# Second-phase constants loaded during the first phase, and the first softmax's normalisation divided between the vector and GpSimd engines

A Trainium2 kernel in raw Bass, reviewed for correctness before it was run.

## The reference

~~~python
import numpy as np
import jax
import jax.numpy as jnp
def _softmax(x, axis=-1):
    return jax.nn.softmax(x, axis=axis)
def _gelu(x):
    return jax.nn.gelu(x, approximate=True)
def _silu(x):
    return jax.nn.silu(x)
def _sigmoid(x):
    return jax.nn.sigmoid(x)
def _layernorm(x, axis=-1, eps=1e-05):
    m = jnp.mean(x, axis=axis, keepdims=True)
    v = jnp.var(x, axis=axis, keepdims=True)
    return (x - m) / jnp.sqrt(v + eps)
def _scatter_add(tgt, idx, src, axis=0):
    return tgt.at[idx].add(src)
def _segment_sum(src, seg, n):
    return jax.ops.segment_sum(src, seg, n)
kernel_name = 'mk_xattn_ffn_d1_seqx_r8_e82345'
def setup_inputs(seed: int=0):
    np.random.seed(seed)
    _w = jnp.asarray
    def _rec_inputs():
        import jax
        import jax.numpy as jnp
        _rk = jax.random.key(seed)
        x = -0.0002928 + 1 * jax.random.normal(jax.random.fold_in(_rk, 1), (32, 128, 128), jnp.float32)
        _lenS = 128 - jax.random.randint(jax.random.fold_in(_rk, 7), (32,), 0, max(1, 128 // 4) + 1, jnp.int32)
        _lenS2 = 128 - jax.random.randint(jax.random.fold_in(_rk, 8), (32,), 0, max(1, 128 // 4) + 1, jnp.int32)
        _ctx_1024P = jax.random.normal(jax.random.fold_in(_rk, 11), (32, 16, 128), jnp.float32)
        _ctx_1024c = jax.random.dirichlet(jax.random.fold_in(_rk, 511), 0.3 * jnp.ones((16,), jnp.float32), (32, 128))
        _ctx_1024t = jnp.einsum('bsk,bkd->bsd', _ctx_1024c, _ctx_1024P)
        _ctx_1024t = _ctx_1024t * jax.lax.rsqrt(jnp.mean(jnp.square(_ctx_1024t)) + 1e-12) * 0.953939
        ctx_1024 = 2.81802e-05 + 1.00001 * (_ctx_1024t + 0.3 * jax.random.normal(jax.random.fold_in(_rk, 611), (32, 128, 128), jnp.float32))
        _validS = jnp.arange(128)[None, :] < _lenS[:, None]
        _validS2 = jnp.arange(128)[None, :] < _lenS2[:, None]
        _causal = jnp.tril(jnp.ones((128, 128), dtype=bool))
        mask_BxS2_bk0 = jnp.logical_not(jnp.broadcast_to(_validS2[:, :], (32, 128)))
        return (x, ctx_1024, mask_BxS2_bk0)
    x, ctx_1024, mask_BxS2_bk0 = _rec_inputs()
    def _L0_xattn_setup():
        import jax, jax.numpy as jnp
        import numpy as np
        NUM_HEADS, NUM_KV, HEAD_DIM, WIDTH = (4, 1, 32, 128)
        MASK_FILL = -2.3819763e+38
        def _apply_rope(x, positions, max_wavelength=10000.0):
            d = x.shape[-1]
            freq_exp = 2.0 / d * jnp.arange(d // 2, dtype=jnp.float32)
            timescale = max_wavelength ** freq_exp
            radians = positions[..., None].astype(jnp.float32) / timescale
            radians = radians[..., None, :]
            sin, cos = (jnp.sin(radians), jnp.cos(radians))
            x1, x2 = jnp.split(x, 2, axis=-1)
            out = jnp.concatenate([x1 * cos - x2 * sin, x2 * cos + x1 * sin], axis=-1)
            return out.astype(x.dtype)
        def _rmsnorm(x, scale):
            var = jnp.mean(jnp.square(x.astype(jnp.float32)), axis=-1, keepdims=True)
            normed = x * jax.lax.rsqrt(var + 1e-06)
            return (normed * (1 + scale)).astype(x.dtype)
        key = jax.random.key(seed)
        ks = jax.random.split(key, 7)
        B, T, S = (8, 64, 256)
        return {'x': jax.random.normal(ks[0], (B, T, WIDTH), jnp.float32), 'mem_seq': jax.random.normal(ks[1], (B, S, WIDTH), jnp.float32), 'mem_mask': jax.random.randint(ks[2], (B, S), 0, 2).astype(bool), 'rms_scale': jax.random.normal(ks[3], (WIDTH,), jnp.float32) * 0.02, 'q_w': jax.random.normal(ks[4], (NUM_HEADS, WIDTH, HEAD_DIM), jnp.float32) / np.sqrt(WIDTH), 'kv_w': jax.random.normal(ks[5], (2, NUM_KV, WIDTH, HEAD_DIM), jnp.float32) / np.sqrt(WIDTH), 'out_w': jax.random.normal(ks[6], (NUM_HEADS, HEAD_DIM, WIDTH), jnp.float32) / np.sqrt(NUM_HEADS * HEAD_DIM)}
    _L0_xattn_all = _L0_xattn_setup()
    _L0_xattn_in = {k: v for k, v in _L0_xattn_all.items() if k in ('rms_scale', 'q_w', 'kv_w', 'out_w')}
    del _L0_xattn_all
    def _L0_ffn_setup():
        import jax, jax.numpy as jnp
        import numpy as np
        S, B, D, H, E, K, F = (128, 4, 128, 16, 8, 2, 512)
        def _ln(x, g, b, eps=1e-05):
            mu = jnp.mean(x, axis=-1, keepdims=True)
            var = jnp.mean((x - mu) ** 2, axis=-1, keepdims=True)
            return (x - mu) * jax.lax.rsqrt(var + eps) * g + b
        key = jax.random.key(seed)
        ks = jax.random.split(key, 8)
        s = 0.02
        return {'src': jax.random.normal(ks[0], (S, B, D), jnp.float32), 'in_proj_w': jax.random.normal(ks[1], (3 * D, D), jnp.float32) * s, 'in_proj_b': jnp.zeros((3 * D,), jnp.float32), 'out_w': jax.random.normal(ks[2], (D, D), jnp.float32) * s, 'out_b': jnp.zeros((D,), jnp.float32), 'gate_w': jax.random.normal(ks[3], (E, D), jnp.float32) * s, 'gate_b': jnp.zeros((E,), jnp.float32), 'w1': jax.random.normal(ks[4], (E, F, D), jnp.float32) * s, 'b1': jnp.zeros((E, F), jnp.float32), 'w2': jax.random.normal(ks[5], (E, D, F), jnp.float32) * s, 'b2': jnp.zeros((E, D), jnp.float32), 'ln1_g': jnp.ones((D,), jnp.float32), 'ln1_b': jnp.zeros((D,), jnp.float32), 'ln2_g': jnp.ones((D,), jnp.float32), 'ln2_b': jnp.zeros((D,), jnp.float32)}
    _L0_ffn_all = _L0_ffn_setup()
    _L0_ffn_in = {k: v for k, v in _L0_ffn_all.items() if k in ('in_proj_w', 'in_proj_b', 'out_w', 'out_b', 'gate_w', 'gate_b', 'w1', 'b1', 'w2', 'b2', 'ln1_g', 'ln1_b', 'ln2_g', 'ln2_b')}
    del _L0_ffn_all
    return {'x': x, 'ctx_1024': ctx_1024, 'mask_BxS2_bk0': mask_BxS2_bk0, 'L0_xattn_rms_scale': _L0_xattn_in['rms_scale'], 'L0_xattn_q_w': _L0_xattn_in['q_w'], 'L0_xattn_kv_w': _L0_xattn_in['kv_w'], 'L0_xattn_out_w': _L0_xattn_in['out_w'], 'L0_ffn_in_proj_w': _L0_ffn_in['in_proj_w'], 'L0_ffn_in_proj_b': _L0_ffn_in['in_proj_b'], 'L0_ffn_out_w': _L0_ffn_in['out_w'], 'L0_ffn_out_b': _L0_ffn_in['out_b'], 'L0_ffn_gate_w': _L0_ffn_in['gate_w'], 'L0_ffn_gate_b': _L0_ffn_in['gate_b'], 'L0_ffn_w1': _L0_ffn_in['w1'], 'L0_ffn_b1': _L0_ffn_in['b1'], 'L0_ffn_w2': _L0_ffn_in['w2'], 'L0_ffn_b2': _L0_ffn_in['b2'], 'L0_ffn_ln1_g': _L0_ffn_in['ln1_g'], 'L0_ffn_ln1_b': _L0_ffn_in['ln1_b'], 'L0_ffn_ln2_g': _L0_ffn_in['ln2_g'], 'L0_ffn_ln2_b': _L0_ffn_in['ln2_b']}
def reference(x, ctx_1024, mask_BxS2_bk0, L0_xattn_rms_scale, L0_xattn_q_w, L0_xattn_kv_w, L0_xattn_out_w, L0_ffn_in_proj_w, L0_ffn_in_proj_b, L0_ffn_out_w, L0_ffn_out_b, L0_ffn_gate_w, L0_ffn_gate_b, L0_ffn_w1, L0_ffn_b1, L0_ffn_w2, L0_ffn_b2, L0_ffn_ln1_g, L0_ffn_ln1_b, L0_ffn_ln2_g, L0_ffn_ln2_b):
    import jax
    import jax.numpy as jnp
    def _L0_xattn_ref(x, mem_seq, mem_mask, rms_scale, q_w, kv_w, out_w):
        import jax, jax.numpy as jnp
        import numpy as np
        NUM_HEADS, NUM_KV, HEAD_DIM, WIDTH = (4, 1, 32, 128)
        MASK_FILL = -2.3819763e+38
        def _apply_rope(x, positions, max_wavelength=10000.0):
            d = x.shape[-1]
            freq_exp = 2.0 / d * jnp.arange(d // 2, dtype=jnp.float32)
            timescale = max_wavelength ** freq_exp
            radians = positions[..., None].astype(jnp.float32) / timescale
            radians = radians[..., None, :]
            sin, cos = (jnp.sin(radians), jnp.cos(radians))
            x1, x2 = jnp.split(x, 2, axis=-1)
            out = jnp.concatenate([x1 * cos - x2 * sin, x2 * cos + x1 * sin], axis=-1)
            return out.astype(x.dtype)
        def _rmsnorm(x, scale):
            var = jnp.mean(jnp.square(x.astype(jnp.float32)), axis=-1, keepdims=True)
            normed = x * jax.lax.rsqrt(var + 1e-06)
            return (normed * (1 + scale)).astype(x.dtype)
        B, S, _ = mem_seq.shape
        T = x.shape[1]
        G = NUM_HEADS // NUM_KV
        xn = _rmsnorm(x, rms_scale)
        mn = _rmsnorm(mem_seq, rms_scale)
        q = jnp.einsum('BTD,NDH->BTNH', xn, q_w)
        kv = jnp.einsum('BSD,cKDH->cBSKH', mn, kv_w)
        k, v = (kv[0], kv[1])
        q_pos = jnp.broadcast_to(jnp.arange(S, T + S), (B, T))
        k_pos = jnp.broadcast_to(jnp.arange(S), (B, S))
        q = _apply_rope(q, q_pos) * HEAD_DIM ** (-0.5)
        k = _apply_rope(k, k_pos)
        q = q.reshape(B, T, NUM_KV, G, HEAD_DIM)
        logits = jnp.einsum('BTKGH,BSKH->BKGTS', q, k, preferred_element_type=jnp.float32)
        masked = jnp.where(mem_mask[:, None, None, None, :], logits, MASK_FILL)
        probs = jax.nn.softmax(masked, axis=-1).astype(x.dtype)
        enc = jnp.einsum('BKGTS,BSKH->BTKGH', probs, v).reshape(B, T, NUM_HEADS, HEAD_DIM)
        return jnp.einsum('BTNH,NHD->BTD', enc, out_w)
    def _L0_ffn_ref(src, in_proj_w, in_proj_b, out_w, out_b, gate_w, gate_b, w1, b1, w2, b2, ln1_g, ln1_b, ln2_g, ln2_b):
        import jax, jax.numpy as jnp
        import numpy as np
        S, B, D, H, E, K, F = (128, 4, 128, 16, 8, 2, 512)
        def _ln(x, g, b, eps=1e-05):
            mu = jnp.mean(x, axis=-1, keepdims=True)
            var = jnp.mean((x - mu) ** 2, axis=-1, keepdims=True)
            return (x - mu) * jax.lax.rsqrt(var + eps) * g + b
        s_len, bsz, d = src.shape
        dh = d // H
        qkv = src @ in_proj_w.T + in_proj_b
        q, k, v = jnp.split(qkv, 3, axis=-1)
        q = q.reshape(s_len, bsz, H, dh)
        k = k.reshape(s_len, bsz, H, dh)
        v = v.reshape(s_len, bsz, H, dh)
        scale = dh ** (-0.5)
        scores = jnp.einsum('sbhd,tbhd->bhst', q, k) * scale
        attn = jax.nn.softmax(scores, axis=-1)
        ctx = jnp.einsum('bhst,tbhd->sbhd', attn, v).reshape(s_len, bsz, d)
        attn_out = ctx @ out_w.T + out_b
        x = _ln(src + attn_out, ln1_g, ln1_b)
        tok = x.reshape(-1, d)
        n_tok = tok.shape[0]
        logits = tok @ gate_w.T + gate_b
        probs = jax.nn.softmax(logits, axis=-1)
        topv, topi = jax.lax.top_k(probs, K)
        topv = topv / jnp.sum(topv, axis=-1, keepdims=True)
        combine = jnp.zeros_like(probs).at[jnp.arange(n_tok)[:, None], topi].set(topv)
        moe_out = jnp.zeros_like(tok)
        for e in range(E):
            h = jax.nn.relu(tok @ w1[e].T + b1[e]) @ w2[e].T + b2[e]
            moe_out = moe_out + combine[:, e:e + 1] * h
        moe_out = moe_out.reshape(s_len, bsz, d)
        return _ln(x + moe_out, ln2_g, ln2_b)
    x = x + _L0_xattn_ref(_layernorm(x, axis=-1), ctx_1024, mask_BxS2_bk0, L0_xattn_rms_scale, L0_xattn_q_w, L0_xattn_kv_w, L0_xattn_out_w)
    x = x + _L0_ffn_ref(_layernorm(x, axis=-1), L0_ffn_in_proj_w, L0_ffn_in_proj_b, L0_ffn_out_w, L0_ffn_out_b, L0_ffn_gate_w, L0_ffn_gate_b, L0_ffn_w1, L0_ffn_b1, L0_ffn_w2, L0_ffn_b2, L0_ffn_ln1_g, L0_ffn_ln1_b, L0_ffn_ln2_g, L0_ffn_ln2_b)
    return x
_drawn_inputs = setup_inputs
def setup_inputs(seed=0):
    import zlib
    import numpy as np
    out = dict(_drawn_inputs(seed))
    spreads = {'L0_ffn_in_proj_b': (0.0, 0.617),
     'L0_ffn_out_b': (0.0, 0.269),
     'L0_ffn_gate_b': (0.0, 0.288),
     'L0_ffn_b1': (0.0, 0.8),
     'L0_ffn_b2': (0.0, 0.276),
     'L0_ffn_ln1_g': (1.0, 0.2),
     'L0_ffn_ln1_b': (0.0, 0.1),
     'L0_ffn_ln2_g': (1.0, 0.2),
     'L0_ffn_ln2_b': (0.0, 0.1)}
    factors = {'L0_xattn_rms_scale': 4.29,
     'L0_ffn_in_proj_w': 8.0,
     'L0_ffn_out_w': 4.713,
     'L0_ffn_w1': 2.806}
    for name, (base, spread) in spreads.items():
        noise = np.random.default_rng([zlib.crc32(name.encode()), seed]).standard_normal(out[name].shape)
        drawn = base * np.exp(spread * noise) if base else spread * noise
        out[name] = jnp.asarray(drawn.astype(out[name].dtype))
    for name, factor in factors.items():
        out[name] = (out[name] * factor).astype(out[name].dtype)
    return out
~~~

## The kernel before

This version passed the check below.

Parts that the change does not touch are left out, as marked.

~~~python
from contextlib import ExitStack
import numpy as np
import concourse.bass as bass
from concourse import mybir
F32 = mybir.dt.float32
F32R = mybir.dt.float32r
BF16 = mybir.dt.bfloat16
U8 = mybir.dt.uint8
U32 = mybir.dt.uint32
ALU = mybir.AluOpType
ACT = mybir.ActivationFunctionType
AX_X = mybir.AxisListType.X
P = 128
D = 128
S = 32
T = 128
NH, HD = 4, 32
FH, FD = 16, 8
QUAD = 4
E, F, FC = 8, 512, 4
ROUTE = 17
GB = 4
NG = S // GB
CT = 16
NC = T // CT
TOK = 512
NQ = CT // 4
FILL = 2.3819763e38
EPS_LN, EPS_RMS = 1e-5, 1e-6
# ... lines 30 to 36 left out
def build(nc, a, out):
    with ExitStack() as whole:
        def sb(name, shape, dt=F32, ctx=whole):
            return ctx.enter_context(nc.sbuf_tensor(name, shape, dt))
        def sem(name):
            return whole.enter_context(nc.semaphore(name))
        dram_res = nc.dram_tensor("residuals", [S, T, 2, D], F32, kind="Internal").ap()
        ident = sb("ident", [P, P])
        q_all = sb("q_all", [P, T, S])
        k_all = sb("k_all", [P, T, S])
        src_all = sb("src_all", [P, T, S])
        w1_hi = sb("w1_hi", [P, E * F], F32R)
        w1_lo = sb("w1_lo", [P, E * F], F32R)
        w2_t = sb("w2_t", [P, E * FC, D])
        proj_t = sb("proj_t", [P, 4, P])
        vec = sb("vec", [P, V_ROWS])
        q_bias = sb("q_bias", [P, 1])
        sel_bf = sb("sel_bf", [3 * E, E, P], BF16)
        ident_bf = sb("ident_bf", [P, P], BF16)
        held = sb("held", [P, 8])
        neg_half = sb("neg_half", [P, 8])
        psum = [whole.enter_context(nc.psum_tensor(f"bank{i}", [P, TOK], F32)) for i in range(4)]
        ps_s = whole.enter_context(nc.psum_tensor("bank_s", [P, 4, TOK], F32))
        block_a(nc, a, sem, psum, ps_s, locals())
        block_b(nc, a, out, sem, psum, ps_s, locals())
def block_a(nc, a, sem, psum, ps_s, m):
    sel_bf, ident_bf = m["sel_bf"], m["ident_bf"]
    held = m["held"]
    ident, q_all, k_all, src_all = m["ident"], m["q_all"], m["k_all"], m["src_all"]
    w1_hi, w1_lo, w2_t, proj_t, vec = m["w1_hi"], m["w1_lo"], m["w2_t"], m["proj_t"], m["vec"]
    q_bias, neg_half, dram_res = m["q_bias"], m["neg_half"], m["dram_res"]
    f0, f1, f2, r0 = psum
    with ExitStack() as ctx:
        def sb(name, shape, dt=F32):
            return ctx.enter_context(nc.sbuf_tensor(name, shape, dt))
        x_all = sb("x_all", [P, S, D])
# ... lines 73 to 75 left out
        proj_rows = sb("proj_rows", [P, 4, P])
        wq_raw = sb("wq_raw", [P, NH, HD])
        kv_raw = sb("kv_raw", [P, 2, HD])
        wo_x = sb("wo_x", [P, D])
        rms1 = sb("rms1", [P, 1])
        wq = sb("wq", [P, NH, HD])
        wq_sw = sb("wq_sw", [P, NH, 2, HD // 2])
        wk = sb("wk", [P, NH, HD])
# ... lines 84 to 103 left out
        v_tok = sb("v_tok", [P, 2, GB, HD])
        neg_max = sb("neg_max", [P, NH, GB])
        row_sum = sb("row_sum", [P, NH, GB])
        row_rec = sb("row_rec", [P, NH, GB])
        probs = sb("probs", [P, NH, GB, T])
        probs_t = sb("probs_t", [P, NH, GB, T])
        enc_t = sb("enc_t", [P, TOK])
        x1 = sb("x1", [P, 2, GB, 2, D])
        sel_f = x1[0:3 * E, 1].rearrange("p b two d -> p (b two) d")
        stats1 = sb("stats1", [P, GB, 6])
        mv1 = sb("mv1", [P, GB, 2])
        var1 = sb("var1", [P, GB])
        rstd1 = sb("rstd1", [P, GB])
        src_t = sb("src_t", [P, TOK])
        ld_x = [sem(f"ld_x{i}") for i in range(2)]
        ld_w = [sem(f"ld_w{i}") for i in range(5)]
        vec_ps, vec_sb = sem("vec_ps"), sem("vec_sb")
        small_w = sem("small_w")
        small_a = sem("small_a")
        w_ps, w_hi_sb, w_lo_sb = sem("w_ps"), sem("w_hi_sb"), sem("w_lo_sb")
        in_stats, in_mv, in_var, in_rstd = sem("in_stats"), sem("in_mv"), sem("in_var"), sem("in_rstd")
        xn_sb, mn_sb = sem("xn_sb"), sem("mn_sb")
        xt_ps, mt_ps, xt_sb, mt_sb = sem("xt_ps"), sem("mt_ps"), sem("xt_sb"), sem("mt_sb")
        fq_ps, fqs_ps, fk_ps, fks_ps, fv_ps = (sem(n) for n in ("fq_ps", "fqs_ps", "fk_ps", "fks_ps", "fv_ps"))
        mask_rdy = sem("mask_rdy")
        rq, rk = sem("rq"), sem("rk")
        q_rdy, k_rdy, v_sb = sem("q_rdy"), sem("k_rdy"), sem("v_sb")
        sc_ps, max_sb, exp_sb, rec_sb, prob_sb = (sem(n) for n in ("sc_ps", "max_sb", "exp_sb", "rec_sb", "prob_sb"))
        pt_ps, pt_sb = sem("pt_ps"), sem("pt_sb")
        enc_ps, enc_sb, op_ps, x1_sb = sem("enc_ps"), sem("enc_sb"), sem("op_ps"), sem("x1_sb")
        st1, mv1_s, var1_s, rstd1_s, src_sb = (sem(n) for n in ("st1", "mv1_s", "var1_s", "rstd1_s", "src_sb"))
        stored = [sem(f"stored{i}") for i in range(2)]
        srct_ps, srct_sb, bq_ps, bq_sb, bk_ps, bk_sb = (
            sem(n) for n in ("srct_ps", "srct_sb", "bq_ps", "bq_sb", "bk_ps", "bk_sb"))
        w1_rows = q_all[:, :, :].rearrange("p a b -> p (a b)").rearrange("p (n d) -> p n d", d=D)
        w2_rows = k_all[:, :, :].rearrange("p a b -> p (a b)").rearrange("p (e f) -> p e f", e=E)
        res_g = dram_res.rearrange("(g b) t two d -> g t b two d", b=GB)
        x_g = a["x"].rearrange("(g b) t d -> g t b d", b=GB)
        c_g = a["ctx"].rearrange("(g b) t d -> g t b d", b=GB)
        def seqs(tile, g):
            return tile[:, bass.ts(g, GB), :]
        def ts_of(tile, g):
            return tile[:, :, bass.ts(g, GB)].rearrange("p t s -> p s t")
        block = ctx.enter_context(nc.Block())
        @block.sync
        def _(sp):
            def load(g):
                sp.dma_start(seqs(x_all, g), x_g[g]).then_inc(ld_x[g % 2], 16)
                sp.dma_start(seqs(c_all, g), c_g[g]).then_inc(ld_x[g % 2], 16)
            load(0)
            sp.dma_start(ident[:, :], a["ident"]).then_inc(ld_w[0], 16)
            for row, n, src in ((V_B1, 32, a["b1"].rearrange("e (c f) -> (e c) f", c=FC)), (V_B2, E, a["b2"]),
                                (V_INB, 3, a["in_b"].rearrange("(c f) -> c f", c=3)),
                                (V_G1, 1, a["ln1_g"].rearrange("(a f) -> a f", a=1)),
                                (V_BE1, 1, a["ln1_b"].rearrange("(a f) -> a f", a=1)),
                                (V_RMS, 1, a["rms"].rearrange("(a f) -> a f", a=1)), (V_GATE, E, a["gate_w"])):
                sp.dma_start(vec_rows[row:row + n, :], src).then_inc(ld_w[0], 16)
            for g in range(1, NG):
                if g >= 2:
                    sp.wait_ge(ld_x[g % 2], g // 2 * 32)
                load(g)
            def step(g, p, first, last):
                sp.wait_ge(src_sb, g * GB + GB)
                sp.dma_start(res_g[g], x1[:, p]).then_inc(stored[p], 16)
            run_steps(sp, NG, step)
            for p in range(2):
                sp.wait_ge(stored[p], 16 + 16 * NG // 2)
        @block.scalar
        def _(act):
            act.dma_start(proj_rows[:, 0:3, :], a["in_w"].rearrange("(c j) d -> j c d", c=3)).then_inc(ld_w[1], 16)
            act.dma_start(proj_rows[:, 3, :], a["out_w"]).then_inc(ld_w[1], 16)
            act.dma_start(wq_raw[:, :, :], a["q_w"].rearrange("n d h -> d n h")).then_inc(ld_w[1], 16)
            act.dma_start(kv_raw[:, :, :], a["kv_w"].rearrange("c k d h -> d (c k) h")).then_inc(ld_w[1], 16)
            act.dma_start(wo_x[:, :], a["wo_x"].rearrange("n h d -> (n h) d")).then_inc(ld_w[1], 16)
            act.dma_start(rope[:, :, :], a["rope"].rearrange("n p t -> p n t")).then_inc(ld_w[2], 16)
            act.dma_start(sel_f[:, :, :], a["expert_sel"]).then_inc(ld_w[2], 16)
            act.dma_start(mask_u8[:, :], a["mask"].rearrange("s t -> (s t)").unsqueeze(0).to_broadcast([P, S * T])
                          ).then_inc(ld_w[2], 16)
            act.wait_ge(ld_w[0], 16 * 8)
# ... lines 183 to 219 left out
            def exps(g, h, first):
                act.wait_ge(max_sb, g * NH + h + 1)
                if not first:
                    act.wait_ge(pt_ps, g * NH - NH + h + 1)
                    act.wait_ge(rec_sb, g * NH - NH + h + 1)
                for b in range(GB):
                    nc.scalar.activation(probs[:, h, b, :], ps_s[:, h, b * T:(b + 1) * T], ACT.Exp,
                                         bias=neg_max[:, h, b:b + 1], accum_out=row_sum[:, h, b:b + 1]
                                         ).then_inc(exp_sb, 1)
            def evac_probs(g, h, first):
                act.wait_ge(pt_ps, g * NH + h + 1)
                if not first:
                    act.wait_ge(enc_ps, g)
# ... lines 233 to 243 left out
            for n in range(16):
                act.wait_ge(w_ps, n + 1)
                dst = w1_hi[:, n * TOK:(n + 1) * TOK] if n < 8 else w2_t[:, (n - 8) * FC:(n - 7) * FC, :]
                nc.scalar.activation(dst, ps_s[:, n % 4, :], ACT.Copy).then_inc(w_hi_sb, 1)
            def step(g, p, first, last):
                if not first:
# ... lines 250 to 276 left out
        def _(dve):
# ... lines 278 to 284 left out
            def stats_in(g, p):
# ... lines 286 to 301 left out
                nc.vector.tensor_scalar(var_in[:, 0:GB], mv[:, 0:GB, 1], 1.0 + EPS_RMS, EPS_RMS * EPS_LN,
                                        ALU.mult, ALU.add).then_inc(in_var, 1)
                nc.vector.tensor_tensor(msq[:, :], mv[:, GB:, 0], mv[:, GB:, 0], ALU.mult).then_inc(in_var, 1)
                dve.wait_ge(in_var, g * 3 + 2)
                nc.vector.scalar_tensor_tensor(var_in[:, GB:], msq[:, :], EPS_RMS, mv[:, GB:, 1], ALU.add, ALU.add
                                               ).then_inc(in_var, 1)
            def norm_x(g):
# ... lines 309 to 311 left out
                for b in range(GB):
                    nc.vector.tensor_scalar(xn[:, b, :], x_all[:, g * GB + b, :], mv[:, b, 0:1], rstd_in[:, b:b + 1],
                                            ALU.subtract, ALU.mult).then_inc(xn_sb, 1)
            def table(n):
                return rope[:, n:n + 1, :].to_broadcast([P, GB, T])
# ... lines 317 to 321 left out
            def rotate(g, n):
                done, dst, bank, table, product = products[n]
                if not isinstance(g, int) or g > 0:
                    dve.wait_ge(q_rdy if n < 2 else k_rdy, g)
                dve.wait_ge(done, g + 1)
                nc.vector.tensor_tensor(cols(dst), cols(bank), table, ALU.mult).then_inc(product, 1)
            def mask_of(g, p):
                nc.vector.tensor_scalar(mask_g[:, p, :], mask_u8[:, bass.ts(g, TOK)], FILL, -FILL, ALU.mult, ALU.add
                                        ).then_inc(mask_rdy, 1)
            def maximum(g, h, first):
                dve.wait_ge(sc_ps, g * NH + h + 1)
                if not first:
                    dve.wait_ge(exp_sb, g * 16 - 16 + 4 * h + 4)
                nc.vector.tensor_reduce(neg_max[:, h, :], ps_s[:, h, :].rearrange("p (s t) -> p s t", s=GB),
                                        AX_X, ALU.max, negate=True).then_inc(max_sb, 1)
            def normalise(g, h, first):
                dve.wait_ge(exp_sb, g * 16 + 4 * h + 4)
                if not first:
                    dve.wait_ge(prob_sb, g * NH - NH + h + 1)
                nc.vector.reciprocal(row_rec[:, h, :], row_sum[:, h, :]).then_inc(rec_sb, 1)
                dve.wait_ge(rec_sb, g * NH + h + 1)
                nc.vector.tensor_tensor(probs[:, h, :, :], probs[:, h, :, :],
                                        row_rec[:, h, :].unsqueeze(2).to_broadcast([P, GB, T]), ALU.mult
                                        ).then_inc(prob_sb, 1)
            def residual(g, p):
                dve.wait_ge(op_ps, g + 1)
                dve.wait_ge(stored[p], g * 8 + (16 - 8 * p))
                nc.vector.tensor_tensor(x1[:, p, :, 0, :], r0[:, :].rearrange("p (s d) -> p s d", s=GB),
                                        seqs(x_all, g), ALU.add).then_inc(x1_sb, 1)
                dve.wait_ge(x1_sb, g + 1)
                for b in range(GB):
                    nc.vector.bn_stats(stats1[:, b, :], x1[:, p, b, 0, :]).then_inc(st1, 1)
                dve.wait_ge(st1, g * GB + GB)
# ... lines 355 to 359 left out
            def normed(g, p):
                dve.wait_ge(rstd1_s, g + 1)
                for b in range(GB):
                    nc.vector.tensor_scalar(x1[:, p, b, 1, :], x1[:, p, b, 0, :], mv1[:, b, 0:1], rstd1[:, b:b + 1],
                                            ALU.subtract, ALU.mult).then_inc(src_sb, 1)
            stats_in(0, 0)
            norm_x(0)
# ... lines 367 to 373 left out
            nc.vector.tensor_scalar(wk[:, :, :], kv_raw[:, 0:1, :].to_broadcast([P, NH, HD]), rms1[:, 0:1], None,
                                    ALU.mult).then_inc(small_w, 1)
            nc.vector.tensor_scalar(wv[:, :], kv_raw[:, 1, :], rms1[:, 0:1], None, ALU.mult).then_inc(small_w, 1)
            nc.vector.tensor_scalar(q_bias[:, :], vec[:, V_INB:V_INB + 1], FD ** -0.5, None, ALU.mult
                                    ).then_inc(small_w, 1)
            dve.wait_ge(small_w, 5)
            for half in range(2):
                for dst, src in ((wq_sw, wq), (wk_sw, wk)):
                    o = (1 - half) * (HD // 2)
                    nc.vector.tensor_copy(dst[:, :, half, :], src[:, :, o:o + HD // 2]).then_inc(small_w, 1)
            mask_of(0, 0)
            for n in range(4):
# ... lines 386 to 418 left out
            normed(NG - 1, (NG - 1) % 2)
        @block.gpsimd
        def _(pool):
            def rstd_of_inputs(g):
                pool.wait_ge(in_var, g * 3 + 3)
                if not isinstance(g, int) or g > 0:
                    pool.wait_ge(xn_sb, g * GB)
                    pool.wait_ge(mn_sb, g * GB)
                nc.gpsimd.tensor_tensor(rstd_in[:, :], var_in[:, :], neg_half[:, :], ALU.pow).then_inc(in_rstd, 1)
            def rotated(g, p):
                pool.wait_ge(rq, g * 2 + 2)
                if not isinstance(g, int) or g > 1:
                    pool.wait_ge(sc_ps, g * NH - NH)
                nc.gpsimd.tensor_tensor(q_r[:, p, :, :], q_cos[:, :].rearrange("p (s t) -> p s t", s=GB),
                                        q_sin[:, :].rearrange("p (s t) -> p s t", s=GB), ALU.add).then_inc(q_rdy, 1)
                pool.wait_ge(rk, g * 2 + 2)
                nc.gpsimd.tensor_tensor(k_r[:, p, :, :], k_cos[:, :].rearrange("p (s t) -> p s t", s=GB),
                                        k_sin[:, :].rearrange("p (s t) -> p s t", s=GB), ALU.add).then_inc(k_rdy, 1)
            def rstd_1(g):
                pool.wait_ge(var1_s, g + 1)
                nc.gpsimd.tensor_tensor(rstd1[:, :], var1[:, :], neg_half[:, 0:GB], ALU.pow).then_inc(rstd1_s, 1)
            pool.wait_ge(small_w, 2)
            rstd_of_inputs(0)
            rotated(0, 0)
            pool.wait_ge(ld_w[0], 16 * 8)
            pool.wait_ge(ld_w[2], 48)
            nc.gpsimd.tensor_copy(ident_bf[:, :], ident[:, :])
            nc.gpsimd.tensor_copy(sel_bf[:, :, :], sel_f[:, :, :])
            def step(g, p, first, last):
                if not last:
                    rstd_of_inputs(g + 1)
                if not first:
                    rstd_1(g - 1)
                if not last:
                    rotated(g + 1, 1 - p)
            run_steps(pool, NG, step)
            rstd_1(NG - 1)
        @block.tensor
        def _(pe):
            pe.wait_ge(ld_w[0], 16 * 8)
            nc.tensor.transpose(r0[:, 0:V_ROWS], vec_rows[:, :], ident[0:V_ROWS, 0:V_ROWS]).then_inc(vec_ps, 1)
            pe.wait_ge(ld_w[1], 80)
            for n in range(4):
# ... lines 462 to 506 left out
            def scores(g, h, p, first):
# ... lines 508 to 514 left out
                if not first:
                    pe.wait_ge(pt_sb, g * NH - NH + h + 1)
                rows = slice(h * HD, (h + 1) * HD)
                for b in range(GB):
                    cols = slice(b * T, (b + 1) * T)
                    nc.tensor.matmul(ps_s[:, h, cols], ones_bf[h * HD:h * HD + 1, :],
                                     mask_g[h * HD:h * HD + 1, p, cols], start=True, stop=False)
                    mm = nc.tensor.matmul(ps_s[:, h, cols], q_r[rows, p, b, :], k_r[rows, p, b, :],
                                          start=False, stop=True)
                mm.then_inc(sc_ps, 1)
            def turn_probs(g, h):
                pe.wait_ge(prob_sb, g * NH + h + 1)
                for b in range(GB):
                    mm = nc.tensor.transpose(ps_s[:, h, b * T:(b + 1) * T], probs[:, h, b, :], ident[:, :])
                mm.then_inc(pt_ps, 1)
            def attend(g, p):
                pe.wait_ge(pt_sb, g * NH + NH)
                pe.wait_ge(v_sb, g + 1)
                pe.wait_ge(bk_sb, g + 1)
                for b in range(GB):
                    for h in range(NH):
                        mm = nc.tensor.matmul(r0[h * HD:(h + 1) * HD, b * T:(b + 1) * T], v_tok[:, p, b, :],
                                              probs_t[:, h, b, :], start=True, stop=True)
# ... lines 538 to 585 left out
                if not first:
                    back_k(g - 1)
            run_steps(pe, NG, step)
            attend(NG - 1, (NG - 1) % 2)
            out_proj(NG - 1)
            back_transposes(NG - 1, (NG - 1) % 2)
            back_q(NG - 1)
            back_k(NG - 1)
def block_b(nc, a, out, sem, psum, ps_s, m):
    sel_bf, ident_bf = m["sel_bf"], m["ident_bf"]
    held = m["held"]
    ident, q_all, k_all, src_all = m["ident"], m["q_all"], m["k_all"], m["src_all"]
    w1_hi, w1_lo, w2_t, proj_t, vec = m["w1_hi"], m["w1_lo"], m["w2_t"], m["proj_t"], m["vec"]
    neg_half, dram_res = m["neg_half"], m["dram_res"]
    h_ps = psum[0:2]
    y_ps, a_ps = psum[2], psum[3]
    with ExitStack() as ctx:
        def sb(name, shape, dt=F32):
            return ctx.enter_context(nc.sbuf_tensor(name, shape, dt))
        quad_mask = sb("quad_mask", [P, QUAD])
        row_mask = sb("row_mask", [P, QUAD])
        iota8 = sb("iota8", [P, NQ, E])
        out_bias = sb("out_bias", [P, D])
        gate_bias = sb("gate_bias", [P, E])
        g2 = sb("g2", [P, D])
        be2 = sb("be2", [P, D])
        q_c = sb("q_c", [P, 2, CT, S])
        s_c = sb("s_c", [P, CT, 4, S])
        k_bd = sb("k_bd", [P, CT, QUAD, S])
        v_bd = sb("v_bd", [P, CT, FH // QUAD, QUAD, FD])
        res = sb("res", [P, 2, NQ, 2, D])
        neg_max = sb("neg_max2", [P, 4, 16])
        row_sum = sb("row_sum2", [P, 4, 16])
        row_rec = sb("row_rec2", [P, 4, 16])
        ex = sb("ex", [P, 4, TOK])
        ex_t = sb("ex_t", [P, 4, TOK])
# ... lines 622 to 644 left out
        comb_b = sb("comb_b", [P, 2, TOK])
        hid = sb("hid", [P, 2, FC, TOK])
        term = sb("term", [P, 2, TOK])
        acc = sb("acc", [P, 2, TOK])
        stats3 = sb("stats3", [P, NQ, 6])
        mv3 = sb("mv3", [P, NQ, 2])
        var3 = sb("var3", [P, NQ])
        rstd3 = sb("rstd3", [P, NQ])
        o_hat = sb("o_hat", [P, NQ, D])
        ld_c = sem("ld_c")
        ld_q = [sem(f"ld_q{i}") for i in range(2)]
        ld_r = [sem(f"ld_r{i}") for i in range(2)]
        s_rdy = sem("s_rdy")
        kbd_rdy, v_ps, v_rdy = sem("kbd_rdy"), sem("v_ps"), sem("v_rdy")
        sc_ps, mx_sb, sub_sb, ex_sb, sum_sb, rec_sb = (sem("b_" + n) for n in ("sc", "mx", "sub", "ex", "sum", "rec"))
        pt_ps, pt_act, pt_dve = sem("b_pt_ps"), sem("b_pt_act"), sem("b_pt_dve")
        av_ps, ctx_sb, ct_ps, ct_sb, o_ps = (sem("b_" + n) for n in ("av_ps", "ctx_sb", "ct_ps", "ct_sb", "o_ps"))
        bias_in, yin_sb = sem("bias_in"), sem("yin_sb")
        st2, mv2_s, var2_s, rstd2_s, yh_sb = (sem("b_" + n) for n in ("st2", "mv2", "var2", "rstd2", "yh"))
# ... lines 664 to 672 left out
        x1b_sb = sem("x1b_sb")
        sent = sem("sent")
        res_c = dram_res.rearrange("s (c q j) two d -> c j s q (two d)", q=NQ, j=4)
        out_c = out.rearrange("s (c q j) d -> c j s q d", q=NQ, j=4)
        block = ctx.enter_context(nc.Block())
        def later(g, k):
            return not isinstance(g, int) or g >= k
        @block.sync
        def _(sp):
            consts = [(quad_mask[:, :], a["quad_mask"]), (row_mask[:, :], a["row_mask"]),
                      (iota8[:, :, :], a["iota8"]),
                      (out_bias[:, :], a["out_b"].unsqueeze(0).to_broadcast([P, D])),
                      (gate_bias[:, :], a["gate_b"].unsqueeze(0).to_broadcast([P, E])),
                      (g2[:, :], a["ln2_g"].unsqueeze(0).to_broadcast([P, D])),
                      (be2[:, :], a["ln2_b"].unsqueeze(0).to_broadcast([P, D]))]
            assert len(consts) == 7
            def load_q(c, p):
                if later(c, 2):
                    sp.wait_ge(sc_ps, c * 4 - 4)
                sp.dma_start(q_c[:, p], q_all[:, bass.ts(c, CT), :]).then_inc(ld_q[p], 16)
            def load_res(c, p):
                for j in range(4):
                    sp.dma_start(res[j * S:(j + 1) * S, p, :, :, :].rearrange("s q two d -> s q (two d)"),
                                 res_c[c, j]).then_inc(ld_r[p], 16)
            def store(c, p):
                sp.wait_ge(of_sb, c + 1)
                for j in range(4):
                    sp.dma_start(out_c[c, j], res[j * S:(j + 1) * S, p, :, 0, :]).then_inc(sent, 16)
            for dst, src in consts:
                sp.dma_start(dst, src).then_inc(ld_c, 16)
            for c in range(2):
                load_q(c, c)
                load_res(c, c)
            with sp.Fori(0, (NC - 2) // 2) as i:
                for p in range(2):
                    load_q(i * 2 + (p + 2), p)
                    store(i * 2 + p, p)
                    sp.wait_ge(sent, (i * 2 + (p + 1)) * 64)
                    load_res(i * 2 + (p + 2), p)
            store(NC - 2, 0)
            store(NC - 1, 1)
            sp.wait_ge(sent, 64 * NC)
        @block.scalar
        def _(act):
            def exps(c, groups=range(4)):
                for g in groups:
                    act.wait_ge(sub_sb, c * 4 + g + 1)
                    nc.scalar.activation(ex[:, g, :], ex[:, g, :], ACT.Exp).then_inc(ex_sb, 1)
            def probs(c):
                for g in range(2):
                    act.wait_ge(pt_ps, c * 4 + g + 1)
# ... lines 724 to 764 left out
            def step(c, p, first, last):
                for e in range(E):
# ... lines 767 to 782 left out
                    if e == 3:
                        probs(c + 1)
                    if e == 6:
                        tokens(c + 1, 1 - p)
                    if e == 7:
                        route_exp(c + 1)
            run_steps(act, NC, step)
            weights(NC - 1, E - 1)
        @block.vector
        def _(dve):
            dve.wait_ge(ld_c, 112)
            def hold(cell):
                nc.vector.memset(held[:, cell:cell + 1], 0.0)
            def keys(c):
                if later(c, 1):
                    dve.wait_ge(sc_ps, c * 4)
                for h in range(QUAD):
                    nc.vector.tensor_scalar(k_bd[:, :, h, :], k_all[:, bass.ts(c, CT), :], quad_mask[:, h:h + 1], None,
                                            ALU.mult).then_inc(kbd_rdy, 1)
            def repeat_tokens(c):
                if later(c, 1):
                    dve.wait_ge(v_ps, c * 4)
                nc.vector.tensor_copy(s_c[:, :, :, :], src_all[:, bass.ts(c, CT), :].unsqueeze(2).to_broadcast(
                    [P, CT, 4, S])).then_inc(s_rdy, 1)
            def values(c):
                mask = row_mask[:, :].unsqueeze(1).unsqueeze(3).to_broadcast([P, 16, QUAD, FD])
                for q in range(NQ):
                    dve.wait_ge(v_ps, c * 4 + q + 1)
# ... lines 811 to 816 left out
            def softmax_in(c, groups=range(4)):
                for g in groups:
                    dve.wait_ge(sc_ps, c * 4 + g + 1)
                    if later(c, 1):
                        dve.wait_ge(sub_sb, c * 4 - 4 + g + 1)
# ... lines 822 to 828 left out
            def sums(c):
                if later(c, 1):
                    dve.wait_ge(rec_sb, c)
                for g in range(4):
                    dve.wait_ge(ex_sb, c * 4 + g + 1)
# ... lines 834 to 836 left out
                if later(c, 1):
                    dve.wait_ge(ctx_sb, c * 4)
                nc.vector.reciprocal(row_rec[:, :, :], row_sum[:, :, :]).then_inc(rec_sb, 1)
            def probs(c):
                for g in range(2, 4):
                    dve.wait_ge(pt_ps, c * 4 + g + 1)
# ... lines 843 to 845 left out
            def context(c):
                dve.wait_ge(av_ps, c + 1)
                dve.wait_ge(rec_sb, c + 1)
                if later(c, 1):
                    dve.wait_ge(ct_ps, c)
                for g in range(4):
                    cols = slice(g * 32, g * 32 + 32)
                    nc.vector.tensor_tensor(
# ... lines 854 to 856 left out
                        row_rec[:, g, :].rearrange("p (q h) -> p q h", q=NQ).unsqueeze(3).to_broadcast(
                            [P, NQ, QUAD, FD]), ALU.mult).then_inc(ctx_sb, 1)
            def norm1(c, p):
                dve.wait_ge(o_ps, c + 1)
# ... lines 861 to 876 left out
            def normed1(c, p):
# ... lines 878 to 881 left out
                for q in range(NQ):
                    nc.vector.tensor_scalar(y_hat[:, q, :], y_in[:, q, :], mv[:, q, 0:1], rstd[:, q:q + 1],
                                            ALU.subtract, ALU.mult).then_inc(yh_sb, 1)
            def tokens(c, p):
                dve.wait_ge(tt_ps, c + 1)
# ... lines 887 to 889 left out
                nc.vector.tensor_scalar(tok_t[:, p, :], ps_s[:, 3, :], vec[:, V_G1:V_G1 + 1], vec[:, V_BE1:V_BE1 + 1],
                                        ALU.mult, ALU.add).then_inc(tok_sb, 1)
                dve.wait_ge(tok_sb, c + 1)
                if later(c, 2):
# ... lines 894 to 933 left out
            def weigh(c, e, p):
# ... lines 935 to 943 left out
                nc.vector.scalar_tensor_tensor(dst, y_ps[:, :], vec[:, V_B2 + e:V_B2 + e + 1], comb_b[:, e % 2, :],
                                               ALU.add, ALU.mult).then_inc(term_sb, 1)
            def finish(c, p):
                dve.wait_ge(z_ps, c + 1)
# ... lines 948 to 957 left out
                for q in range(NQ):
                    nc.vector.tensor_scalar(o_hat[:, q, :], z[:, q, :], mv3[:, q, 0:1], rstd3[:, q:q + 1],
                                            ALU.subtract, ALU.mult).then_inc(oh_sb, 1)
                dve.wait_ge(oh_sb, c * NQ + NQ)
                nc.vector.tensor_tensor(o_hat[:, :, :], o_hat[:, :, :], g2[:, :].unsqueeze(1).to_broadcast([P, NQ, D]),
                                        ALU.mult).then_inc(om_sb, 1)
                dve.wait_ge(om_sb, c + 1)
                dve.wait_ge(x1b_sb, c + 1)
# ... lines 966 to 978 left out
            def step(c, p, first, last):
# ... lines 980 to 995 left out
                if not last:
                    probs(c + 1)
                    context(c + 1)
                weigh(c, 3, p)
# ... lines 1000 to 1005 left out
                weigh(c, 5, p)
                weigh(c, 6, p)
                if not last:
                    routing(c + 1)
            run_steps(dve, NC, step)
            weigh(NC - 1, E - 1, 1)
            finish(NC - 1, 1)
        @block.gpsimd
        def _(pool):
            pool.wait_ge(ld_c, 112)
            def biases(c, p):
                pool.wait_ge(ld_r[p], c * 32 + (64 - 32 * p))
                nc.gpsimd.tensor_tensor(res[:, p, :, 1, :], res[:, p, :, 1, :],
                                        out_bias[:, :].unsqueeze(1).to_broadcast([P, NQ, D]), ALU.add
                                        ).then_inc(bias_in, 1)
                nc.gpsimd.tensor_tensor(res[:, p, :, 0, :], res[:, p, :, 0, :],
                                        be2[:, :].unsqueeze(1).to_broadcast([P, NQ, D]), ALU.add).then_inc(x1b_sb, 1)
            def rstd_1(c):
                pool.wait_ge(var2_s, c + 1)
                if later(c, 1):
                    pool.wait_ge(yh_sb, c * NQ)
                nc.gpsimd.tensor_tensor(rstd[:, :], var[:, :], neg_half[:, 0:NQ], ALU.pow).then_inc(rstd2_s, 1)
            def rstd_2(c):
                pool.wait_ge(var3_s, c + 1)
                nc.gpsimd.tensor_tensor(rstd3[:, :], var3[:, :], neg_half[:, 0:NQ], ALU.pow).then_inc(rstd3_s, 1)
            def add(c, e, p):
                pool.wait_ge(term_sb, c * E + e + 1)
                if later(c, 1) or e > 1:
                    pool.wait_ge(acc_sb, c * (E - 1) + e - 1)
                nc.gpsimd.tensor_tensor(acc[:, p, :], acc[:, p, :], term[:, e % 2, :], ALU.add).then_inc(acc_sb, 1)
            def residual(c, p):
                pool.wait_ge(acc_sb, (c + 1) * (E - 1))
                nc.gpsimd.tensor_tensor(acc[:, p, :], acc[:, p, :], tok_t[:, p, :], ALU.add).then_inc(z_sb, 1)
            biases(0, 0)
            rstd_1(0)
            def step(c, p, first, last):
# ... lines 1042 to 1052 left out
                    rstd_1(c + 1)
                for e in range(4, E - 1):
                    add(c, e, p)
            run_steps(pool, NC, step)
            add(NC - 1, E - 1, 1)
            residual(NC - 1, 1)
            rstd_2(NC - 1)
        @block.tensor
        def _(pe):
            pe.wait_ge(ld_c, 112)
            def values(c):
                pe.wait_ge(s_rdy, c + 1)
                if later(c, 1):
                    pe.wait_ge(route, c * ROUTE - ROUTE + 1)
                for q in range(NQ):
                    for j in range(4):
                        mm = nc.tensor.matmul(ps_s[:, q, j * P:(j + 1) * P], s_c[:, q * 4 + j, :, :], proj_t[:, 2, :],
                                              start=True, stop=True)
                    mm.then_inc(v_ps, 1)
            def scores_wait(c, p):
                pe.wait_ge(ld_q[p], c * 8 + (16 - 8 * p))
                pe.wait_ge(kbd_rdy, c * QUAD + QUAD)
                pe.wait_ge(v_rdy, c * 4 + 4)
            def scores(c, p, q):
                for g in range(4):
# ... lines 1078 to 1082 left out
                    if q == NQ - 1:
                        mm.then_inc(sc_ps, 1)
            def probs(c, groups=range(4)):
                for g in groups:
                    pe.wait_ge(ex_sb, c * 4 + g + 1)
# ... lines 1088 to 1140 left out
            def hidden(c, e, p, half, before_last=None):
# ... lines 1142 to 1144 left out
                for f in (2 * half, 2 * half + 1):
# ... lines 1146 to 1152 left out
                    if f % 2 and before_last:
                        before_last()
                    nc.tensor.matmul(dst, w1_lo[:, cols], tok_hi[:, p, :], start=False, stop=True).then_inc(h_rdy, 1)
            def expert_out(c, e, half):
                if half == 0 and (later(c, 1) or e):
# ... lines 1158 to 1218 left out
_NAMES = {
# ... lines 1220 to 1225 left out
def constants():
# ... lines 1227 to 1229 left out
    for n, first in ((0, T), (2, 0)):
        angle = (np.arange(first, first + T, dtype=np.float32)[:, None] / scale).T
        cos, sin = np.cos(angle), np.sin(angle)
        rope[n] = np.tile(np.concatenate([cos, cos]), (NH, 1))
        rope[n + 1] = np.tile(np.concatenate([-sin, sin]), (NH, 1))
# ... lines 1235 to 1245 left out
def kernel(**inputs):
# ... lines 1247 to 1251 left out
    for name, array in {**given, **constants()}.items():
        arrays[f"in_{name}"] = array
        args[name] = nc.dram_tensor(f"in_{name}", array.shape, mybir.dt.from_np(array.dtype), kind="ExternalInput").ap()
    out = nc.dram_tensor("out_x", [S, T, D], F32, kind="ExternalOutput").ap()
# ... lines 1256 to 1259 left out
~~~

## The change

The seven small constant tensors of the second phase move to kernel-lifetime SBUF and are loaded by the sync engine during block A. Block B can then start without waiting for its own constant loads. In block A the multiplication of the softmax numerators by the reciprocal row sums is shared: GpSimd takes heads 0 and 2, VectorE keeps heads 1 and 3 and computes every reciprocal. The completion semaphore `prob_sb` becomes a pair, one per producing engine, so that each count has a single writer.

~~~diff
--- before.py
+++ after.py
@@ -50,8 +50,15 @@
         w2_t = sb("w2_t", [P, E * FC, D])
         proj_t = sb("proj_t", [P, 4, P])
         vec = sb("vec", [P, V_ROWS])
         q_bias = sb("q_bias", [P, 1])
+        quad_mask = sb("quad_mask", [P, QUAD])
+        row_mask = sb("row_mask", [P, QUAD])
+        iota8 = sb("iota8", [P, NQ, E])
+        out_bias = sb("out_bias", [P, D])
+        gate_bias = sb("gate_bias", [P, E])
+        g2 = sb("g2", [P, D])
+        be2 = sb("be2", [P, D])
         sel_bf = sb("sel_bf", [3 * E, E, P], BF16)
         ident_bf = sb("ident_bf", [P, P], BF16)
         held = sb("held", [P, 8])
         neg_half = sb("neg_half", [P, 8])
@@ -59,8 +66,10 @@
         ps_s = whole.enter_context(nc.psum_tensor("bank_s", [P, 4, TOK], F32))
         block_a(nc, a, sem, psum, ps_s, locals())
         block_b(nc, a, out, sem, psum, ps_s, locals())
 def block_a(nc, a, sem, psum, ps_s, m):
+    quad_mask, row_mask, iota8, out_bias, gate_bias, g2, be2 = (
+        m[n] for n in ("quad_mask", "row_mask", "iota8", "out_bias", "gate_bias", "g2", "be2"))
     sel_bf, ident_bf = m["sel_bf"], m["ident_bf"]
     held = m["held"]
     ident, q_all, k_all, src_all = m["ident"], m["q_all"], m["k_all"], m["src_all"]
     w1_hi, w1_lo, w2_t, proj_t, vec = m["w1_hi"], m["w1_lo"], m["w2_t"], m["proj_t"], m["vec"]
@@ -115,8 +124,9 @@
         var1 = sb("var1", [P, GB])
         rstd1 = sb("rstd1", [P, GB])
         src_t = sb("src_t", [P, TOK])
         ld_x = [sem(f"ld_x{i}") for i in range(2)]
+        ld_k = sem("ld_k")
         ld_w = [sem(f"ld_w{i}") for i in range(5)]
         vec_ps, vec_sb = sem("vec_ps"), sem("vec_sb")
         small_w = sem("small_w")
         small_a = sem("small_a")
@@ -127,9 +137,10 @@
         fq_ps, fqs_ps, fk_ps, fks_ps, fv_ps = (sem(n) for n in ("fq_ps", "fqs_ps", "fk_ps", "fks_ps", "fv_ps"))
         mask_rdy = sem("mask_rdy")
         rq, rk = sem("rq"), sem("rk")
         q_rdy, k_rdy, v_sb = sem("q_rdy"), sem("k_rdy"), sem("v_sb")
-        sc_ps, max_sb, exp_sb, rec_sb, prob_sb = (sem(n) for n in ("sc_ps", "max_sb", "exp_sb", "rec_sb", "prob_sb"))
+        sc_ps, max_sb, exp_sb, rec_sb = (sem(n) for n in ("sc_ps", "max_sb", "exp_sb", "rec_sb"))
+        prob_sb = [sem("prob_pool"), sem("prob_dve")]
         pt_ps, pt_sb = sem("pt_ps"), sem("pt_sb")
         enc_ps, enc_sb, op_ps, x1_sb = sem("enc_ps"), sem("enc_sb"), sem("op_ps"), sem("x1_sb")
         st1, mv1_s, var1_s, rstd1_s, src_sb = (sem(n) for n in ("st1", "mv1_s", "var1_s", "rstd1_s", "src_sb"))
         stored = [sem(f"stored{i}") for i in range(2)]
@@ -161,14 +172,24 @@
             for g in range(1, NG):
                 if g >= 2:
                     sp.wait_ge(ld_x[g % 2], g // 2 * 32)
                 load(g)
+            consts = [(quad_mask[:, :], a["quad_mask"]), (row_mask[:, :], a["row_mask"]),
+                      (iota8[:, :, :], a["iota8"]),
+                      (out_bias[:, :], a["out_b"].unsqueeze(0).to_broadcast([P, D])),
+                      (gate_bias[:, :], a["gate_b"].unsqueeze(0).to_broadcast([P, E])),
+                      (g2[:, :], a["ln2_g"].unsqueeze(0).to_broadcast([P, D])),
+                      (be2[:, :], a["ln2_b"].unsqueeze(0).to_broadcast([P, D]))]
+            assert len(consts) == 7
+            for dst, src in consts:
+                sp.dma_start(dst, src).then_inc(ld_k, 16)
             def step(g, p, first, last):
                 sp.wait_ge(src_sb, g * GB + GB)
                 sp.dma_start(res_g[g], x1[:, p]).then_inc(stored[p], 16)
             run_steps(sp, NG, step)
             for p in range(2):
                 sp.wait_ge(stored[p], 16 + 16 * NG // 2)
+            sp.wait_ge(ld_k, 16 * 7)
         @block.scalar
         def _(act):
             act.dma_start(proj_rows[:, 0:3, :], a["in_w"].rearrange("(c j) d -> j c d", c=3)).then_inc(ld_w[1], 16)
             act.dma_start(proj_rows[:, 3, :], a["out_w"]).then_inc(ld_w[1], 16)
@@ -336,14 +357,16 @@
                                         AX_X, ALU.max, negate=True).then_inc(max_sb, 1)
             def normalise(g, h, first):
                 dve.wait_ge(exp_sb, g * 16 + 4 * h + 4)
                 if not first:
-                    dve.wait_ge(prob_sb, g * NH - NH + h + 1)
+                    dve.wait_ge(prob_sb[h % 2], g * 2 - 2 + h // 2 + 1)
                 nc.vector.reciprocal(row_rec[:, h, :], row_sum[:, h, :]).then_inc(rec_sb, 1)
+                if h % 2 == 0:
+                    return
                 dve.wait_ge(rec_sb, g * NH + h + 1)
                 nc.vector.tensor_tensor(probs[:, h, :, :], probs[:, h, :, :],
                                         row_rec[:, h, :].unsqueeze(2).to_broadcast([P, GB, T]), ALU.mult
-                                        ).then_inc(prob_sb, 1)
+                                        ).then_inc(prob_sb[1], 1)
             def residual(g, p):
                 dve.wait_ge(op_ps, g + 1)
                 dve.wait_ge(stored[p], g * 8 + (16 - 8 * p))
                 nc.vector.tensor_tensor(x1[:, p, :, 0, :], r0[:, :].rearrange("p (s d) -> p s d", s=GB),
@@ -433,8 +456,13 @@
                                         q_sin[:, :].rearrange("p (s t) -> p s t", s=GB), ALU.add).then_inc(q_rdy, 1)
                 pool.wait_ge(rk, g * 2 + 2)
                 nc.gpsimd.tensor_tensor(k_r[:, p, :, :], k_cos[:, :].rearrange("p (s t) -> p s t", s=GB),
                                         k_sin[:, :].rearrange("p (s t) -> p s t", s=GB), ALU.add).then_inc(k_rdy, 1)
+            def normalise(g, h):
+                pool.wait_ge(rec_sb, g * NH + h + 1)
+                nc.gpsimd.tensor_tensor(probs[:, h, :, :], probs[:, h, :, :],
+                                        row_rec[:, h, :].unsqueeze(2).to_broadcast([P, GB, T]), ALU.mult
+                                        ).then_inc(prob_sb[0], 1)
             def rstd_1(g):
                 pool.wait_ge(var1_s, g + 1)
                 nc.gpsimd.tensor_tensor(rstd1[:, :], var1[:, :], neg_half[:, 0:GB], ALU.pow).then_inc(rstd1_s, 1)
             pool.wait_ge(small_w, 2)
@@ -446,10 +474,12 @@
             nc.gpsimd.tensor_copy(sel_bf[:, :, :], sel_f[:, :, :])
             def step(g, p, first, last):
                 if not last:
                     rstd_of_inputs(g + 1)
+                normalise(g, 0)
                 if not first:
                     rstd_1(g - 1)
+                normalise(g, 2)
                 if not last:
                     rotated(g + 1, 1 - p)
             run_steps(pool, NG, step)
             rstd_1(NG - 1)
@@ -522,9 +552,9 @@
                     mm = nc.tensor.matmul(ps_s[:, h, cols], q_r[rows, p, b, :], k_r[rows, p, b, :],
                                           start=False, stop=True)
                 mm.then_inc(sc_ps, 1)
             def turn_probs(g, h):
-                pe.wait_ge(prob_sb, g * NH + h + 1)
+                pe.wait_ge(prob_sb[h % 2], g * 2 + h // 2 + 1)
                 for b in range(GB):
                     mm = nc.tensor.transpose(ps_s[:, h, b * T:(b + 1) * T], probs[:, h, b, :], ident[:, :])
                 mm.then_inc(pt_ps, 1)
             def attend(g, p):
@@ -591,8 +621,10 @@
             back_transposes(NG - 1, (NG - 1) % 2)
             back_q(NG - 1)
             back_k(NG - 1)
 def block_b(nc, a, out, sem, psum, ps_s, m):
+    quad_mask, row_mask, iota8, out_bias, gate_bias, g2, be2 = (
+        m[n] for n in ("quad_mask", "row_mask", "iota8", "out_bias", "gate_bias", "g2", "be2"))
     sel_bf, ident_bf = m["sel_bf"], m["ident_bf"]
     held = m["held"]
     ident, q_all, k_all, src_all = m["ident"], m["q_all"], m["k_all"], m["src_all"]
     w1_hi, w1_lo, w2_t, proj_t, vec = m["w1_hi"], m["w1_lo"], m["w2_t"], m["proj_t"], m["vec"]
@@ -601,15 +633,8 @@
     y_ps, a_ps = psum[2], psum[3]
     with ExitStack() as ctx:
         def sb(name, shape, dt=F32):
             return ctx.enter_context(nc.sbuf_tensor(name, shape, dt))
-        quad_mask = sb("quad_mask", [P, QUAD])
-        row_mask = sb("row_mask", [P, QUAD])
-        iota8 = sb("iota8", [P, NQ, E])
-        out_bias = sb("out_bias", [P, D])
-        gate_bias = sb("gate_bias", [P, E])
-        g2 = sb("g2", [P, D])
-        be2 = sb("be2", [P, D])
         q_c = sb("q_c", [P, 2, CT, S])
         s_c = sb("s_c", [P, CT, 4, S])
         k_bd = sb("k_bd", [P, CT, QUAD, S])
         v_bd = sb("v_bd", [P, CT, FH // QUAD, QUAD, FD])
@@ -650,9 +675,8 @@
         mv3 = sb("mv3", [P, NQ, 2])
         var3 = sb("var3", [P, NQ])
         rstd3 = sb("rstd3", [P, NQ])
         o_hat = sb("o_hat", [P, NQ, D])
-        ld_c = sem("ld_c")
         ld_q = [sem(f"ld_q{i}") for i in range(2)]
         ld_r = [sem(f"ld_r{i}") for i in range(2)]
         s_rdy = sem("s_rdy")
         kbd_rdy, v_ps, v_rdy = sem("kbd_rdy"), sem("v_ps"), sem("v_rdy")
@@ -678,15 +702,8 @@
         def later(g, k):
             return not isinstance(g, int) or g >= k
         @block.sync
         def _(sp):
-            consts = [(quad_mask[:, :], a["quad_mask"]), (row_mask[:, :], a["row_mask"]),
-                      (iota8[:, :, :], a["iota8"]),
-                      (out_bias[:, :], a["out_b"].unsqueeze(0).to_broadcast([P, D])),
-                      (gate_bias[:, :], a["gate_b"].unsqueeze(0).to_broadcast([P, E])),
-                      (g2[:, :], a["ln2_g"].unsqueeze(0).to_broadcast([P, D])),
-                      (be2[:, :], a["ln2_b"].unsqueeze(0).to_broadcast([P, D]))]
-            assert len(consts) == 7
             def load_q(c, p):
                 if later(c, 2):
                     sp.wait_ge(sc_ps, c * 4 - 4)
                 sp.dma_start(q_c[:, p], q_all[:, bass.ts(c, CT), :]).then_inc(ld_q[p], 16)
@@ -697,10 +714,8 @@
             def store(c, p):
                 sp.wait_ge(of_sb, c + 1)
                 for j in range(4):
                     sp.dma_start(out_c[c, j], res[j * S:(j + 1) * S, p, :, 0, :]).then_inc(sent, 16)
-            for dst, src in consts:
-                sp.dma_start(dst, src).then_inc(ld_c, 16)
             for c in range(2):
                 load_q(c, c)
                 load_res(c, c)
             with sp.Fori(0, (NC - 2) // 2) as i:
@@ -789,9 +804,8 @@
             run_steps(act, NC, step)
             weights(NC - 1, E - 1)
         @block.vector
         def _(dve):
-            dve.wait_ge(ld_c, 112)
             def hold(cell):
                 nc.vector.memset(held[:, cell:cell + 1], 0.0)
             def keys(c):
                 if later(c, 1):
@@ -1011,9 +1025,8 @@
             weigh(NC - 1, E - 1, 1)
             finish(NC - 1, 1)
         @block.gpsimd
         def _(pool):
-            pool.wait_ge(ld_c, 112)
             def biases(c, p):
                 pool.wait_ge(ld_r[p], c * 32 + (64 - 32 * p))
                 nc.gpsimd.tensor_tensor(res[:, p, :, 1, :], res[:, p, :, 1, :],
                                         out_bias[:, :].unsqueeze(1).to_broadcast([P, NQ, D]), ALU.add
@@ -1058,9 +1071,8 @@
             residual(NC - 1, 1)
             rstd_2(NC - 1)
         @block.tensor
         def _(pe):
-            pe.wait_ge(ld_c, 112)
             def values(c):
                 pe.wait_ge(s_rdy, c + 1)
                 if later(c, 1):
                     pe.wait_ge(route, c * ROUTE - ROUTE + 1)
~~~

## The check

The check is the build for the chip, then a run in the instruction-level simulator with its race detector on. The run must end, and the outputs must be finite and agree with the reference within bounds. The ways it can end:

A. it passes
B. a data race: two accesses to the same memory (SBUF, PSUM or DRAM) that nothing orders, a PSUM bank conflict among them
C. a semaphore race: a wait that different increments can meet, or an increment or clear that is not ordered with a wait and can change what the wait sees
D. deadlock or hang: instructions wait on each other for ever, whether the build finds the cycle, the simulator stops, or the run times out
E. NaN or inf turns up in an output or on the way
F. wrong values: finite, but they differ from the reference by more than the check allows
G. a read of memory that was never written or still holds another tile's data, or an access out of bounds
H. the build refuses the kernel: no space, an operand or instruction that the hardware rules do not allow, or a check of the builder such as low-precision accumulation
I. the chip stops the program with an error

## The review, before the run

**Softmax buffers**

- **`probs[:, h]`, RAW.** ACT writes it and increments `exp_sb`. VectorE waits `g * 16 + 4 * h + 4` before the reciprocal, which increments `rec_sb`. GpSimd waits `rec_sb` at `g * NH + h + 1`, so ACT → DVE → Pool is a complete chain.
- **`probs[:, h]`, WAR.** `exps` for the next group waits `pt_ps`. PE increments that only after `turn_probs` has waited `prob_sb[h % 2]`, which covers the in-place multiply of either engine.
- **`row_rec[:, h]`.** The next reciprocal waits `prob_sb[h % 2]` at `g * 2 - 2 + h // 2 + 1`. For g=1 this gives 1, 1, 2, 2 for h=0..3, which are the counts left by group 0. For g=7 it gives 13, 13, 14, 14, also right.
- **`row_sum`.** `exps` still waits `rec_sb`, and every head still increments it once, before the early `return`. Its count stays 4 per group.
- **`turn_probs`.** It waits `g * 2 + h // 2 + 1`. Group 0 gives 1, 1, 2, 2, and group 7 gives 15, 15, 16, 16. Each semaphore ends at 16 from 8 groups of two. A head cannot be released by the other engine's increment.
- **PSUM bank h.** `turn_probs` overwrites scores that VectorE and ACT have read. The maximum reaches ACT by `max_sb`. The exponentials reach VectorE by `exp_sb`, then Pool by `rec_sb`, then PE by `prob_sb[0]`. GpSimd touches only SBUF, which the Trainium skill's PSUM page requires.

**Constants**

- The seven DMAs give 112 on `ld_k`, and SP waits `16 * 7` before it leaves block A.
- Other engines then depend on the end of the block. Existing code already depends on it: block B's `load_q` reads `q_all`, and `keys` reads `k_all`, with no semaphore from block A.
- The new tensors are allocated in `whole`, so no block A tensor shares their bytes. Shapes and sources are unchanged.
- Every shown use of `ld_c` is removed.

**Space**

The seven tensors cost 16+16+128+512+32+512+512 = 1728 bytes per partition while block A is live. The kernel-lifetime tensors shown come to about 103 KB. Block A is estimated at about 102 KB, with omitted allocations inferred from use. The total is near 207,000 bytes against about 208 KiB, the usable figure in the Trainium skill's SBUF page. It should fit, but the `sel_f` alias into `x1` shows that space is managed closely. Block B's total does not change.

**Semaphore number**

The change adds one net: `ld_k` replaces `ld_c`, and `prob_sb` splits. The visible total is below the 256 on the core, of which some are reserved.

**Progress: the place that deserves least trust**

GpSimd now runs `rstd_of_inputs(g + 1)`, `normalise(g, 0)`, `rstd_1(g - 1)`, `normalise(g, 2)`, `rotated(g + 1, 1 - p)` in order. Three things must hold in the omitted VectorE and PE step bodies.

- VectorE must issue reciprocal (g,0) before `normed(g - 1)`. That call waits `rstd1_s`, which now sits behind `normalise(g, 0)`.
- PE must issue `out_proj(g - 1)` before `turn_probs(g, 2)`, because `rstd_1(g - 1)` needs the residual from `op_ps`.
- `stats_in(g + 1)` must not depend on `turn_probs(g, 0)`.

`evac_probs` waits `enc_ps` at g, and `back_k(g - 1)` closes PE's step, so `attend(g - 1)` belongs early in step g. Placing one multiply on each side of `rstd_1` fits a VectorE order in which the residual work lies among the normalisations. At g=0 there is no `rstd_1`. On the last step no input or rotation work remains, and `rstd_1(NG - 1)` follows both multiplies. No cycle appears in the visible code.

**Operands and numerics**

The GpSimd call is an fp32 `tensor_tensor` multiply in place with a stride-0 operand. `biases` already uses GpSimd in place with a broadcast. The value computed is the same product, over fully written tiles.

Chances: A 76%, B 4%, C 2%, D 9%, E 1%, F 2%, G 1%, H 5%, I 0%.

Forecast: A

## The result

The version passed the check.

## Why

The pass settles that the build found room for the kernel, the run ended, the race detector reported nothing, and the values agree with the reference. The shown lines explain most of this.

**Two producers of normalised probabilities.** GpSimd finishes heads 0 and 2 and increments `prob_sb[0]`. VectorE finishes heads 1 and 3 and increments `prob_sb[1]`. Each semaphore gets two increments per group from one engine. PE waits `prob_sb[h % 2]` for `g * 2 + h // 2 + 1`, which is 1, 1, 2, 2 in group 0 and 15, 15, 16, 16 in group 7.

A single shared count with the old target `g * NH + h + 1` would have broken this. VectorE could finish head 1 while GpSimd was still on head 0. PE's wait for 1 would then be met by the wrong head, and PE would transpose a tile still being multiplied (not run).

**Inputs of the GpSimd multiply.** `normalise` on GpSimd waits only for `rec_sb`. That is enough, because VectorE waits `dve.wait_ge(exp_sb, g * 16 + 4 * h + 4)` before the reciprocal that increments `rec_sb`. The chain covers both `row_rec` and the numerators in `probs`. The early `return` stands after that increment, so `rec_sb` still gains four per group. Placed before the reciprocal, it would have left even heads adding nothing to `rec_sb`. In group 0 head 1 would bring the count to 1, which meets GpSimd's wait for head 0 although no reciprocal of head 0 was computed, and VectorE's own wait for 2 would never be met (not run).

**Reuse of `row_rec` and `probs`.** For even heads the reader of `row_rec` is now another engine. `dve.wait_ge(prob_sb[h % 2], g * 2 - 2 + h // 2 + 1)` makes VectorE wait for it. A longer chain gives the same order: `exps` waits `pt_ps` of the previous group, PE raises `pt_ps` after its `prob_sb` wait, and VectorE waits `exp_sb`. The `pt_ps` link also protects `probs` from early overwriting.

**Constants across the blocks.** The seven DMAs write while block A's tensors are live, so their targets must not share bytes with those tensors. They are allocated with `whole` as context. Left in block B's `ExitStack`, they would not exist when block A issues its loads. Allocated in block A's own `ctx`, their bytes would be free for block B's tensors (not run).

The three `ld_c` waits could go because SP ends block A with `sp.wait_ge(ld_k, 16 * 7)`. Block B already reads `q_all` and `k_all` with no semaphore from block A, so it relied on the block's end before this change.

**GpSimd's order.** In one step GpSimd runs `rstd_of_inputs(g + 1)`, `normalise(g, 0)`, `rstd_1(g - 1)`, `normalise(g, 2)`, `rotated(g + 1, 1 - p)`. A cycle through GpSimd would need something that an earlier item waits for to depend, directly or through several engines, on a later item. The run ended, so the actual orders contain none.

**Not settled.** The VectorE and PE step bodies are largely left out, so the lines that rule out the cycle cannot be quoted. The free space left in SBUF is an estimate; only the fact that the build accepted it is known. Nothing shown tells whether the kernel became faster.

## On a chip

The pass does not show timing on a chip. The Trainium skill's SBUF page says a GpSimd instruction that reads SBUF contends with a VectorE instruction that has two SBUF inputs, and the two `normalise` multiplies are such a pair. The one that starts second may block until the other has finished; no chip run is shown.

## The review in hindsight

The forecast was right. The deciding step was counting the split semaphores: "Group 0 gives 1, 1, 2, 2, and group 7 gives 15, 15, 16, 16", together with the remark that neither engine's increment can release the other's head. Following `exp_sb` to `rec_sb` closed the next question, why GpSimd needs no wait of its own on the exponentials.

The place it trusted least was the order inside GpSimd's step, and its three conditions follow from the shown waits. It left out a fourth. `rotated(g + 1, 1 - p)` now stands behind `normalise(g, 2)`. So nothing that reciprocal 2 of group g needs may wait for the `q_rdy` or `k_rdy` of group g+1. The visible `rotate(g, n)` waits for `q_rdy` or `k_rdy` at `g`, the count that group g-1 completes, so even a call for group g+1 fits; the omitted step bodies would have to confirm the rest.

On `row_rec` it named the explicit wait but not the chain through `pt_ps` and `exp_sb` that also orders the reuse. Neither gap affected the forecast.

## What to carry to other kernels

When work behind one semaphore is split between two engines, give each producer its own semaphore and recompute every target from that producer's increments per trip. Check that an early return leaves in place every increment that others count.

When loads move ahead of a phase boundary, check that their buffers outlive both phases and that an engine waits for the full count before the boundary, or each reader after it. Only the full increment means that all the data has landed.

When an in-order engine gains a waiting instruction, list what now stands behind it and check that none of it is needed to end the wait.
